# A change to a kernel

A Trainium2 kernel in Tile. Each change is traced through the code before it is run; then its result is given, and at the end why.

## The inputs

From the reference program:

~~~python
kernel_name = 'mk_conv_preact_d4_conv_nchw128_c5f77c'
~~~

The reference program's inputs, by name, type and shape:

~~~text
x: float32 [8, 128, 56, 56]
L0_conv_W_qkv: float32 [128, 384]
L0_conv_b_qkv: float32 [384]
L0_conv_lepe_w: float32 [128, 1, 3, 3]
L0_conv_lepe_b: float32 [128]
L0_conv_W_o: float32 [128, 128]
L0_conv_b_o: float32 [128]
L1_conv_gamma: float32 [128]
L1_conv_beta: float32 [128]
L1_conv_w_in: float32 [256, 128]
L1_conv_b_in: float32 [256]
L1_conv_w_ih: float32 [512, 256]
L1_conv_b_ih: float32 [512]
L1_conv_w_hh: float32 [512, 512]
L1_conv_b_hh: float32 [512]
L1_conv_w_out: float32 [128, 512]
L1_conv_b_out: float32 [128]
L2_conv_w3: float32 [128, 128, 3, 3]
L2_conv_w1: float32 [128, 128]
L2_conv_b: float32 [128, 128]
L3_conv_w1: float32 [128, 128, 3, 3]
L3_conv_w2: float32 [128, 128, 3, 3]
L3_conv_gamma1: float32 [128]
L3_conv_beta1: float32 [128]
L3_conv_mean1: float32 [128]
L3_conv_var1: float32 [128]
L3_conv_gamma2: float32 [128]
L3_conv_beta2: float32 [128]
L3_conv_mean2: float32 [128]
L3_conv_var2: float32 [128]
~~~

## The kernel

This version passes the check below. Parts that the changes do not touch are left out, as marked.

~~~python
import itertools
from contextlib import ExitStack
import ml_dtypes
import numpy as np
import concourse.bass as bass
import concourse.tile as tile
from concourse import mybir
from concourse._compat import with_exitstack
F32 = mybir.dt.float32
I32 = mybir.dt.int32
BF16 = mybir.dt.bfloat16
U32 = mybir.dt.uint32
AF = mybir.ActivationFunctionType
ALU = mybir.AluOpType
AX = mybir.AxisListType
PSUM = bass.MemoryType.PSUM
P = 128
B = 8
HW = 56
NPX = HW * HW
NW = 7
WS = 8
NWIN = NW * NW
WPX = WS * WS
BLK = NW * WPX
NBLK = NPX // BLK
TOPK = 4
# ... lines 28 to 31 left out
HP = PW // 2
SPAN = WS // 2 * HP
# ... lines 34 to 37 left out
TC = 186
LEAD = NCH * TC - NPX
WARM = 56
# ... lines 41 to 44 left out
def conv_stack_kernel(ctx: ExitStack, tc: tile.TileContext, a: dict, out: bass.AP):
    nc = tc.nc
    const = ctx.enter_context(tc.tile_pool(name="const", bufs=1))
    xpool = ctx.enter_context(tc.tile_pool(name="x", bufs=1))
    small = ctx.enter_context(tc.tile_pool(name="small", bufs=2))
    dram = ctx.enter_context(tc.tile_pool(name="dram", bufs=1, space=bass.MemoryType.DRAM))
    X = xpool.tile([P, B, NPX], F32, name="X")
# ... lines 52 to 56 left out
    def load_x(b, lo, hi, engine):
        cols = slice(lo * BLK, hi * BLK)
        engine.dma_start(X[:, b, cols], a["x"][b][:, cols])
# ... lines 60 to 64 left out
    root = const.tile([P, 1], F32, name="root")
# ... lines 66 to 68 left out
    def inv_std(var, n, name):
        sd = small.tile([P, n], F32, name=f"sd_{name}", tag=f"sd{n}")
        nc.scalar.activation(sd, var, AF.Sqrt, bias=eps)
        r = small.tile([P, n], F32, name=f"r_{name}", tag=f"r{n}")
        nc.vector.reciprocal(r, sd)
        return sd, r
    def channel_stats(b, mv, name):
        st = small.tile([P, NBLK, 6], F32, name=f"st_{name}", tag="st")
        for i in range(NBLK):
            nc.vector.bn_stats(st[:, i, :], X[:, b, i * BLK : (i + 1) * BLK])
        nc.vector.bn_aggr(mv, st.rearrange("p i s -> p (i s)"))
    def group_stats(mean, var, n, psum, tag, name):
        pm = psum.tile([P, n], F32, name=f"pm_{name}", tag=tag)
        nc.tensor.matmul(pm, gavg, mean, start=True, stop=True)
        gm = small.tile([P, n], F32, name=f"gm_{name}", tag=f"gm{n}")
        nc.vector.tensor_copy(gm, pm)
        d = small.tile([P, n], F32, name=f"d_{name}", tag=f"d{n}")
        nc.vector.tensor_sub(d, mean, gm)
        e = small.tile([P, n], F32, name=f"e_{name}", tag=f"e{n}")
# ... lines 88 to 91 left out
        return gm, d, pv
    def group_norm(b, psum, tag, name, mv=None):
        if mv is None:
            mv = small.tile([P, 2], F32, name=f"mv_{name}", tag="mv")
            channel_stats(b, mv, name)
        gm, _, pv = group_stats(mv[:, 0:1], mv[:, 1:2], 1, psum, tag, name)
        _, r = inv_std(pv, 1, name)
        return gm, r
# ... lines 100 to 105 left out
    with ExitStack() as l0:
        c0 = l0.enter_context(tc.tile_pool(name="c0", bufs=1))
        strip = l0.enter_context(tc.tile_pool(name="strip", bufs=2))
        win = l0.enter_context(tc.tile_pool(name="win", bufs=2))
        ps_s = l0.enter_context(tc.tile_pool(name="ps_s", bufs=1, space=PSUM))
        ps_t = l0.enter_context(tc.tile_pool(name="ps_t", bufs=1, space=PSUM))
# ... lines 112 to 141 left out
        vpix = [dram.tile([NWIN + 1, WPX, P], F32, name=f"vpix{i}", tag=f"vpix{i}") for i in range(B)]
# ... lines 143 to 148 left out
                    vimg[k][lo : lo + 2, :, at : at + HP].rearrange("l c x -> c l x"),
                    vrow[0][:, : 2 * HP].rearrange("p (l x) -> p l x", l=2),
                )
        OUTS = 2 * NW
        outs = c0.tile([P, OUTS, WPX], F32, name="outs")
        xw = samp.tile([P, NWIN, WPX], F32, name="xw", bufs=1)
        xwf = xw.rearrange("p w x -> p (w x)")
        qs, ks, selrs, v3s, lepes, st1, norms = {}, {}, {}, {}, {}, {}, {}
# ... lines 157 to 163 stand in the diff
            return pool.tile(shape, dtype, name=name, tag=tag)
        def store(wait, engine, dst, src):
            if wait:
                later.append(lambda: nc.gpsimd.dma_start(dst, src))
            else:
                engine.dma_start(dst, src)
        def measure(b):
            st = norms[b] = {}
            mv = small.tile([P, 2], F32, name=f"mv0_{b}", tag="mv0", bufs=3)
            stt = small.tile([P, NBLK, 6], F32, name=f"st0_{b}", tag="st0", bufs=3)
            def stats(i):
                nc.vector.bn_stats(stt[:, i, :], X[:, b, i * BLK : (i + 1) * BLK])
# ... lines 176 to 180 left out
            def mean_end():
                st["gm"] = small.tile([P, 1], F32, name=f"gm0_{b}", tag="gm0", bufs=4)
                nc.vector.tensor_copy(st["gm"], st["pm"])
                d = small.tile([P, 1], F32, name=f"d0_{b}", tag="d0")
                nc.vector.tensor_sub(d, mv[:, 0:1], st["gm"])
                st["e"] = small.tile([P, 1], F32, name=f"e0_{b}", tag="e0")
                nc.vector.tensor_mul(st["e"], d, d)
                nc.vector.tensor_add(st["e"], st["e"], mv[:, 1:2])
            def var_mm():
                st["pv"] = psum([P, 1], f"pv0_{b}")
                nc.tensor.matmul(st["pv"], gavg, st["e"], start=True, stop=True)
            def first_root():
                sd = small.tile([P, 1], F32, name="sd0", tag="sd1")
# ... lines 194 to 200 stand in the diff
                y = st["r"] = small.tile([P, 1], F32, name=f"r0_{b}", tag="r0", bufs=4)
                nc.vector.tensor_scalar(v, st["pv"], EPS, None, ALU.add)
                nc.vector.tensor_scalar(t.bitcast(I32), v.bitcast(I32), 1, None, ALU.logical_shift_right)
                nc.vector.tensor_scalar(
                    y.bitcast(I32), t.bitcast(I32), -1.0, float(0x5F3759DF), ALU.mult, ALU.add
                )
                for c in (3.0, 12.0, 768.0):
# ... lines 208 to 213 stand in the diff
            xm = samp.tile([P, NWIN], F32, name=f"xm_{b}", tag="xm", bufs=1)
            first = samp.tile([P, NWIN, WPX], F32, name="vp_first", tag="kT") if b == 0 else None
            kT = samp.tile([P, NWIN, WPX], F32, name=f"kT_{b}", tag="kT")
            ks[b] = kT
            def normalise(i, scalar=False):
                dst = xw[:, i * NW : (i + 1) * NW, :].rearrange("p j (a c u v) -> p a c u j v", a=2, c=2, u=4)
                src = X[:, b, i * BLK : (i + 1) * BLK].rearrange("p (u a j v c) -> p a c u j v", u=4, a=2, v=4, c=2)
                for k in itertools.product(range(2), range(2)):
                    to, x = dst[:, k[0], k[1]], src[:, k[0], k[1]]
                    if scalar:
                        nc.scalar.activation(to, x, AF.Identity, bias=st["off"], scale=st["r"])
                    else:
                        nc.vector.tensor_scalar(to, x, st["gm"], st["r"], ALU.subtract, ALU.mult)
            def sums(i):
                wins = slice(i * NW, (i + 1) * NW)
                nc.vector.tensor_reduce(xm[:, wins], xw[:, wins, :], AX.X, ALU.add)
# ... lines 230 to 237 left out
            def keys_end(i):
                dst = kT[:, i * NW : (i + 1) * NW, :].rearrange("p w x -> p (w x)")
                nc.scalar.activation(dst, st["pk", i], AF.Identity, bias=bqkv[:, 1:2])
            def image_mm(i):
                st["pv", i] = psum([P, 4 * WS // 2, NW, WS // 2], f"pvt_{b}_{i}")
                x = xw[:, i * NW : (i + 1) * NW, :].rearrange("p j (s v) -> p s j v", v=WS // 2)
                nc.tensor.matmul(st["pv", i], wvi, x, start=True, stop=True)
            def image_end(i):
                t = vrow[(b * NBLK + i) % 2]
                to = t.rearrange("p (s x) -> p s x", s=4)[:, :, :SPAN].rearrange("p s (u x) -> p s u x", x=HP)
                nc.scalar.activation(
                    to[:, :, :, : HP - 1], st["pv", i].rearrange("p (s u) j v -> p s u (j v)", s=4),
# ... lines 250 to 265 left out
            def pixels_end(n):
# ... lines 267 to 270 left out
                else:
                    t = vps[(b * NW + n) % 2]
# ... lines 273 to 276 left out
                if n < NW - 1:
# ... lines 278 to 280 left out
                else:
                    nc.scalar.copy(mixed(t[:WPX, :1]), straight(pv[:WPX, :1]))
                    store(b, nc.sync, vpix[b][w0], t[:WPX, 0, :])
# ... lines 284 to 287 left out
            def means_end():
                st["qk"] = []
                for s, (mul, bias) in enumerate(((QSCALE / WPX, bqs), (1.0 / WPX, bqkv[:, 1:2]))):
                    t = samp.tile([P, NWIN], F32, name=f"qkw_{b}_{s}", tag=f"qkw{s}", bufs=1)
                    nc.vector.tensor_scalar(t, st["pw"][:, s], mul, bias, ALU.mult, ALU.add)
                    st["qk"].append(t)
# ... lines 294 to 296 left out
            def route_end():
# ... lines 298 to 303 left out
                sel = samp.tile([NWIN, TOPK], I32, name=f"sel_{b}", tag="sel", bufs=1)
                nc.vector.tensor_scalar(sel, topi[:, :TOPK], float(NWIN - 1), None, ALU.min)
                selrs[b] = samp.tile([1, NWIN * TOPK], I32, name=f"selr_{b}", tag="selr")
# ... lines 307 to 317 left out
        def queries(b, i):
            st = {}
            def mm():
                st["pq"] = psum([P, BLK], f"pq_{b}_{i}")
                nc.tensor.matmul(st["pq"], wqkv[:, :P], xwf[:, i * BLK : (i + 1) * BLK], start=True, stop=True)
            def end():
                q = qs[b, i] = strip.tile([P, NW, 2, WPX], F32, name=f"q_{b}_{i}", tag="q", bufs=2)
                for h in range(2):
                    nc.scalar.activation(
                        q[:, :, h], st["pq"].rearrange("p (j x) -> p j x", x=WPX), AF.Identity,
                        bias=qbias[:, h : h + 1], scale=qscale[:, h : h + 1],
                    )
            return fill(mm, end)
        def neighbours(b, i):
            t = strip.tile([P, MID, SPAN], F32, name=f"v3_{b}_{i}", tag="v3", bufs=1)
            flat = vimg[b % 2].rearrange("l (c g) x -> (l c) g x", g=MID)
            for k in range(4):
                at = (i * WS // 2 + k // 2) * HP + k % 2
                n = min(SPAN, HP * HP - at)
                nc.gpsimd.dma_start(t[k * CL : (k + 1) * CL, :, :n], flat[:, :, at : at + n])
            v3s[b, i] = t
        def depthwise(b, i):
            st, odd = {}, (b * NBLK + i) % 2
            def mm():
                t = v3s.pop((b, i))
                pl = st["pl"] = psum([P, 4, 8, 4, 4], f"plep_{b}_{i}")
                part = list(t.ap[0])
                for m in range(4):
                    for g in range(4):
                        n = 4 * g + m
                        patch = bass.AP(t.tensor, t.offset + n * SPAN, [part, [4, NW], [HP, 4], [1, 4]])
                        nc.tensor.matmul(
                            pl[g * CL : (g + 1) * CL, m, odd : odd + NW], wlep[:, n, :], patch, start=True, stop=True,
                        )
            def end():
                nc.vector.memset(st["pl"][:, :, (1 - odd) * NW], 0.0)
                t = lepes[b * NBLK + i] = strip.tile([P, 4, 4, CL], F32, name=f"lep_{b}_{i}", tag="lep")
                nc.vector.transpose(
                    t.rearrange("p m n r -> p (m n r)"), st["pl"].rearrange("p m j u v -> p (m j u v)")
                )
                if (b, i) != (B - 1, NBLK - 1):
                    later.append(lambda: neighbours(*divmod(b * NBLK + i + 1, NBLK)))
            return fill(mm, end, True)
        def join(p):
# ... lines 362 to 368 stand in the diff
        def project(b, i):
            st, cols = {}, slice(i * BLK, (i + 1) * BLK)
            def mm():
                st["py"] = psum([P, 2, 2, 4, HW // 2], f"py_{b}_{i}")
                at = (b * NBLK + i) % 2 * NW
                x = outs[:, at : at + NW].rearrange("p j (s v) -> p s j v", v=WS // 2)
                nc.tensor.matmul(st["py"].rearrange("p a c u (j v) -> p (a c u) j v", v=WS // 2), wo, x, start=True, stop=True)
            def end():
                x = X[:, b, cols].rearrange("p (u a x c) -> p a c u x", u=4, a=2, c=2)
                for k in itertools.product(range(2), range(2)):
                    to, y = x[:, k[0], k[1]], st["py"][:, k[0], k[1]]
                    nc.vector.scalar_tensor_tensor(to, y, bo2, to, ALU.add, ALU.add)
                later.append(lambda: nc.gpsimd.dma_start(xkeep[b][:, cols], X[:, b, cols]))
            return fill(mm, end)
        def measured(b, i):
            if i == 0:
                st1[b] = small.tile([P, NBLK, 6], F32, name=f"st1_{b}", tag="st1")
            nc.vector.bn_stats(st1[b][:, i, :], X[:, b, i * BLK : (i + 1) * BLK])
            if i == NW - 1:
                nc.vector.bn_aggr(mv1[:, b, :], st1[b].rearrange("p i s -> p (i s)"))
        wins, pairs = {}, {}
# ... lines 390 to 392 left out
        def loaded(src, engine):
            return nc.values_load_multi_w_load_instructions(
                src, engines=[engine], min_val=0, max_val=NWIN - 1,
                skip_runtime_bounds_check_because="indices of maxima over 49 values, clamped to 48",
            )[1]
        def chosen(W, t, engine):
            if (engine, W, t) not in known:
                b, w = divmod(W, NWIN)
                if engine == mybir.EngineType.Activation:
                    at = selrs[b].rearrange("p (w t) -> p w t", t=TOPK)[:, w : min(w + 8, NWIN), t]
                    known.update(((engine, W + k, t), v) for k, v in enumerate(loaded(at, engine)))
                else:
                    vs = loaded(selrs[b][0:1, w * TOPK : min(w + 4, NWIN) * TOPK], engine)
                    known.update(((engine, W + k // TOPK, k % TOPK), v) for k, v in enumerate(vs))
            return known[engine, W, t]
        def gather(W):
            for W in (W, W + 1):
                b, w = divmod(W, NWIN)
                i, j = divmod(w, NW)
                kw = win.tile([P, TOPK, WPX], F32, name=f"ks_{W}", tag="ks", bufs=5)
                for t in range(TOPK):
                    at = chosen(W, t, mybir.EngineType.Pool)
                    nc.gpsimd.tensor_copy(kw[:, t : t + 1, :], ks[b][:, bass.ds(at, 1), :])
                wins[W] = dict(kw=kw.rearrange("p t x -> p (t x)"), qm=qs[b, i][:, j])
        def section(W, c):
            return 4 * (W % RING) + 2 * c + 1
        def fetch(p, last=None):
            for W, t in itertools.product((2 * p, 2 * p + 1), range(TOPK)):
                if last is not None and last != ((W % 2, t) == (1, TOPK - 1)):
                    continue
                h = (t % 2) * WPX
                engine, kind = {0: (nc.scalar, ET.Activation), 2 * TOPK - 1: (nc.gpsimd, ET.Pool)}.get(
                    W % 2 * TOPK + t, (nc.sync, ET.SP))
                dma = engine.dma_start(
                    ring[h : h + WPX, section(W, t // 2), :],
                    vpix[W // NWIN][bass.ds(chosen(W, t, kind), 1)].rearrange("o x c -> (o x) c"),
                )
                if kind == ET.Pool:
                    continue
                dma.then_inc(landed[W % RING], 16)
                tc.no_tile_sem_insts.add(dma.ins.name)
# ... lines 434 to 440 stand in the diff
                w = wins[2 * p + o]
# ... lines 442 to 453 stand in the diff
            nc.gpsimd.tensor_tensor(halves[:, :, :, 1], nmax, halves[:, :, :, 0], ALU.subtract)
        def flip(p):
            t = pairs[p]["flip"] = psum([P, 2, P], f"flip_{p}", BF16)
            for o in range(2):
                nc.tensor.transpose(t[:, o, :], halves[:, o].rearrange("p g c -> p (g c)"), ident)
        def flipped(p):
            t = pairs[p]["nm"] = win.tile([P, 2, P], BF16, name=f"nm_{p}", tag="nm", bufs=1)
            nc.scalar.copy(t, pairs[p]["flip"])
        def shifted(p):
            s_ = pairs[p]
            s_["t"] = [ps_t.tile([P, 2, 2, P], F32, name=f"t_{p}_{g}", tag=f"t{g}") for g in range(4)]
            for g in range(4):
                r = slice(g * CL, g * CL + 2)
                nc.tensor.matmul(
                    s_["t"][g], ones[r],
                    s_["nm"][r].rearrange("p (o c) q -> p o c q", c=1).broadcast_to((2, 2, 2, P)),
                    start=True, stop=False, skip_group_check=True,
                )
            for o in range(2):
                w = wins.pop(2 * p + o)
                for c in range(2):
                    for g in range(4):
                        h = slice(g * CL, (g + 1) * CL)
                        nc.tensor.matmul(
                            s_["t"][g][:, o, c], w["kw"][h, c * P : (c + 1) * P],
                            w["qm"][h].rearrange("p h x -> p (h x)"),
                            start=False, stop=(o == 1 and c == 1), skip_group_check=True,
                        )
            s_["e"] = []
        def exponentials(p, g):
            s_ = pairs[p]
            s_["e"].append(win.tile([P, 2, 2, P], F32, name=f"e_{p}_{g}", tag="e", bufs=6))
            nc.scalar.activation(s_["e"][g], s_["t"][g], AF.Exp)
        def values(p):
            s_ = pairs[p]
            flat = ring.rearrange("p s c -> p (s c)")
            for W in (2 * p, 2 * p + 1):
                nc.tensor.wait_ge(landed[W % RING], 16 * (TOPK - W % 2) * (W // RING + 1))
            po = s_["po"] = psum([P, 2, 4, 2, MID], f"po_{p}")
            for o in range(2):
                for h in range(2):
                    for c in range(2):
                        for g in range(4):
                            at = (section(2 * p + o, c) - h) * P + 2 * g + h
                            mm = nc.tensor.matmul(
                                po[g * CL : (g + 1) * CL, h, :, o], flat[:, at : at + 8 * CL - 7 : 8],
                                s_["e"][g][:, o, c, h * WPX : (h + 1) * WPX], start=(c == 0), stop=(c == 1),
# ... lines 501 to 503 left out
        def turned(p):
            s_ = pairs[p]
            t = s_["turned"] = win.tile([P, 2, 4, CL], F32, name=f"turned_{p}", tag="turned", bufs=1)
            nc.vector.transpose(t.rearrange("p h k r -> p (h k r)"), s_["po"].rearrange("p h k o x -> p (h k o x)"))
        def divide(p):
            t = pairs[p]["turned"]
            part, at = list(t.ap[0]), t.offset
            den = bass.AP(t.tensor, at + 16, [part, [CL, 4], [4 * CL - 16, 2]])
# ... lines 512 to 525 stand in the diff
            return made[make, b]
        def job(ready, due, get, scalar=False, size=ONE, name=None, behind=()):
            jobs.append((due, ready, len(jobs), get, scalar, size, name, behind))
        def hook(p, f):
            hooks.setdefault(p, []).append(f)
        def pair_of(b, w):
            return (b * NWIN + w) // 2
        order = l0.enter_context(ExitStack())
        order.enter_context(tc.manual_schedule(engines={ET.PE, ET.Activation, ET.DVE, ET.Pool}))
# ... lines 535 to 539 left out
        nc.scalar.activation(root, eps, AF.Sqrt)
        warm(3, BLK)
        warm(4, P)
        stats, mean, var = made[measure, 0] = measure(0)
# ... lines 544 to 549 left out
        nc.vector.tensor_scalar(bqs, bqkv[:, 0:1], QSCALE, None, ALU.mult)
        nc.vector.tensor_scalar(qscale, hmask, QSCALE, None, ALU.mult)
        nc.vector.tensor_scalar(qbias, hmask, bqs, None, ALU.mult)
        _, keys, image, pixels, means, route, normalise, sums = made[preparation, 0] = preparation(0)
        for i in (1, 3, 5):
            normalise(i, True)
        for f, i in ((normalise, 0), (normalise, 2), (sums, 0), (sums, 1), (normalise, 4), (sums, 2), (sums, 3),
                     (normalise, 6), (sums, 4), (sums, 5), (sums, 6), (once(measure, 1)[0], 0),
                     (once(measure, 1)[0], 1)):
# ... lines 559 to 561 left out
        run(means)
        pixels[0][0]()
        run(route)
        pixels[0][1]()
        run(queries(0, 0))
        for i in range(2, 4):
            once(measure, 1)[0](i)
        for f in (image[0], image[1], *pixels[1:]):
# ... lines 570 to 583 stand in the diff
            nc.tensor.matmul(t, wo, lbv, start=True, stop=True)
            nc.vector.tensor_add(bo2, t, bo)
        hook(0, offset)
        for b in range(B):
# ... lines 588 to 596 stand in the diff
                for i in range(NBLK):
                    hook(max(at[i] - 8, FIRST + i // 2), lambda b=b, i=i: load_x(b, i, i + 1, nc.gpsimd))
            for i in range(4 * (b == 1), NBLK):
                loose.append((at[i] - (b > 1), at[i], 5, lambda b=b, i=i: once(measure, b)[0](i)))
            job(at[-1] + 1, at[-1] + (3 if b == 1 else 5), lambda b=b: once(measure, b)[1], False, LIGHT, ("mean", b))
            job(at[-1] + 2, at[-1] + (4 if b == 1 else 6), lambda b=b: once(measure, b)[2], False, LIGHT,
                ("var", b), [("mean", b)])
            at = [pair_of(b - 1, i * NW) - 5 for i in range(NBLK)]
            if b == 1:
# ... lines 606 to 613 stand in the diff
                job(at[min(i + 1, NBLK - 1)] + 1, due - 1, lambda b=b, i=i: once(preparation, b)[3][i])
            job(at[-1] + 1, due - 2, lambda b=b: once(preparation, b)[4], False, LIGHT, ("means", b))
            job(at[-1] + 2, due - 1, lambda b=b: once(preparation, b)[5], False, LIGHT, ("route", b),
                [("means", b)])
        jobs.sort(key=lambda t: t[:3])
        placed = {}
        plan = {}
        for p in range(FIRST, END + 6):
            ready = [t for t in jobs if t[1] <= p and all(placed.get(k, p) < p for k in t[7])]
            light, long = (next((t for t in ready if t[5] == k), None) for k in (LIGHT, LONG))
            ready = [t for t in ready if t[5] == ONE]
            one = next((t for t in ready if not t[4]), None)
            if long:
                two = long
            else:
                two = next((t for t in ready if t is not one), None)
            if light and two and two[4] and p < light[0]:
                light = None
            plan[p] = (one, two, light)
            for t in filter(None, plan[p]):
                assert p <= t[0], ("late", p, t)
                jobs.remove(t)
                placed[t[6]] = p
        assert not jobs
        weight = dict.fromkeys(range(FIRST - 1, END + 6), 0)
        for b, i in itertools.product(range(B), range(NBLK)):
# ... lines 640 to 648 stand in the diff
            p = min(range(lo, min(hi, END + 5) + 1), key=lambda p: (weight[p], p))
            weight[p] += n
            hook(p, f)
        weights = []
        def fetch_gates():
            t = samp.tile([P, NWIN, WPX], F32, name="w_gates", tag="kT").rearrange("p w x -> p (w x)")
            weights.extend((t[:, : KH * RH].rearrange("p (k h) -> p k h", h=RH),
                            t[:, KH * RH : (KH + KI) * RH].rearrange("p (k h) -> p k h", h=RH)))
# ... lines 657 to 660 left out
            nc.sync.dma_start(weights[2], a["w_in_t"])
            nc.sync.dma_start(weights[3], a["w_out_t"].rearrange("(k p) o -> p k o", p=P))
        hook(pair_of(B - 1, 2 * NW), fetch_gates)
        hook(END - 8, fetch_ends)
        cut = 0
        for k, (name, n) in enumerate(VECTORS):
            hook(END // 2 + k, lambda name=name, n=n, cut=cut: nc.gpsimd.dma_start(
                vecs[:, cut : cut + n], a["L1_conv_" + name].rearrange("(c p) -> p c", p=P)))
            cut += n
# ... lines 670 to 679 stand in the diff
            later.clear()
        def every(fs):
            for f in fs:
                f()
        def rest():
            every(tails)
            tails.clear()
        def root_table(p):
            if p == END - 1:
                nc.scalar.activation(root, eps, AF.Sqrt)
# ... lines 690 to 702 stand in the diff
                    acts[f"exp{g}"] = lambda g=g: exponentials(p + 1, g)
# ... lines 704 to 711 stand in the diff
                acts["gather"] = lambda: gather(2 * p + 6)
            if one:
                acts.update(one=one[0], end1=one[1])
            if two:
                acts.update(two=two[0], end2=two[1])
            if light:
                acts.update(light=light[0], lit=light[1])
            longer = plan[p][1] and plan[p][1][5] == LONG
            for name in (LONGER if longer else SHORT).split():
                if name in acts:
                    slot = dict(one="two", two="one").get(name, name) if longer else name
                    begun.append(SLOTS.get(slot, SLOTS["tails"]))
                    acts[name]()
# ... lines 725 to 732 left out
        for _ in range(n):
            nc.tensor.matmul(t, gavg, gavg, start=True, stop=True)
    with ExitStack() as l1:
        c1 = l1.enter_context(tc.tile_pool(name="c1", bufs=1))
        pre = ExitStack()
        ps_1 = pre.enter_context(tc.tile_pool(name="ps_1", bufs=1, space=PSUM))
        whh, wih, win_t, wout = weights
        at = np.cumsum([0] + [n for _, n in VECTORS])
# ... lines 741 to 750 left out
        gm, d, pv = group_stats(mean, var, B, ps_1, "pa", "l1")
# ... lines 752 to 756 left out
        nc.vector.tensor_reduce(mu, t, AX.X, ALU.add)
        nc.vector.tensor_scalar(mu, mu, 1.0 / B, None, ALU.mult)
        ctr = keep.tile([P, B], F32, name="ctr")
        nc.vector.scalar_tensor_tensor(ctr, sd, mu, gm, ALU.mult, ALU.add)
# ... lines 761 to 767 left out
        nc.vector.tensor_reduce(vb, vr, AX.X, ALU.add)
        nc.vector.tensor_scalar(vb, vb, 1.0 / B, None, ALU.mult)
        sdb, rb = inv_std(vb, 1, "l1b")
        nc.scalar.activation(root, sdb, AF.Tanh)
        nc.vector.tensor_mul(rb, rb, gamma)
        scl = keep.tile([P, B], F32, name="scl")
        nc.vector.tensor_scalar(scl, r, rb, None, ALU.mult)
# ... lines 775 to 777 left out
        ps_r = fast.enter_context(tc.tile_pool(name="ps_r", bufs=1, space=PSUM))
        ps_a = fast.enter_context(tc.tile_pool(name="ps_a", bufs=1, space=PSUM))
        NC = NCH * B
# ... lines 781 to 786 left out
        def pieces(t):
            c = 0 if t >= LEAD else 1
            at = c * TC + t - LEAD
            return c, X[:, :, at : at + (NCH - 1 - c) * TC + 1 : TC].rearrange("p b c -> p c b")
        CHUNK = 32
        cuts = list(range(0, TC, CHUNK)) + [TC]
        own_, rest = X[:, 0, : TC - LEAD], X[:, 0, TC - LEAD :].rearrange("p (c t) -> p c t", t=TC)
        tiles = [rest[:, :, lo:hi] for lo, hi in zip(cuts, cuts[1:])]
        tiles.insert(-1, own_[:, : cuts[-2] - LEAD])
        tiles.append(own_[:, cuts[-2] - LEAD :])
# ... lines 797 to 804 left out
        def centred(s):
            xn = row.tile([P, 2, NCH, B], F32, name=f"xn_{s}", tag="xn")
            for t in range(2):
# ... lines 808 to 814 left out
                nc.gpsimd.tensor_tensor(
                    xn[:, t, c:], xn[:, t, c:],
                    scl.rearrange("p (o b) -> p o b", o=1).broadcast_to((P, NCH - c, B)), ALU.mult,
                )
            return xn
        def shrunk(s, xn):
            inp = row.tile([P, KI, 2, NC], F32, name=f"inp_{s}", tag="inp")
            pis = []
            for m in range(KI):
                pi = ps_a.tile([P, 2, NCH, B], F32, name=f"pi_{s}_{m}", tag=f"pi{m}")
                nc.tensor.matmul(pi, win_t[:, m * P : (m + 1) * P], xn, start=True, stop=True)
                pis.append(pi.rearrange("p t c b -> p t (c b)"))
# ... lines 827 to 869 left out
        def step(s, g, prev, hs):
            ps = [ps_r.tile([P, 2, NC], F32, name=f"ps_{s}_{f}", tag=f"ps{f}") for f in range(2)]
            def mm(f, ks):
                for i in range(2):
                    m = 2 * f + i
                    for k in ks:
                        nc.tensor.matmul(
                            ps[f][:, i], whh[:, k, m * P : (m + 1) * P],
# ... lines 878 to 880 left out
            def end(f, n):
                v = row.tile([P, 2, NC], F32, name=f"v_{s}_{f}", tag=f"v{f}")
                for i in range(0, 2, n):
                    to = hs[f][:, s % 2, i : i + n].rearrange("p k c b -> p k (c b)")
                    x = g[:, 2 * f + i : 2 * f + i + n]
                    if prev:
                        nc.vector.tensor_tensor(v[:, i : i + n], ps[f][:, i : i + n], x, ALU.add)
                        x = v[:, i : i + n]
                    nc.scalar.activation(to, x, AF.Tanh)
# ... lines 890 to 907 left out
        with tc.manual_schedule(engines={ET.PE, ET.Activation, ET.DVE, ET.Pool}):
            END = WARM + TC
# ... lines 910 to 917 left out
            for s in range(0, END, 2):
# ... lines 919 to 922 left out
                if more:
                    ahead = shrunk(s + 2, xn)
# ... lines 925 to 931 left out
                if more:
                    inp, d, nxt = ahead, differences(s + 2, ahead), gates(s + 2)
# ... lines 934 to 973 left out
        while part.shape[1] > held.shape[1]:
            half = part.shape[1] // 2
            out_ = part[:, :half] if half > held.shape[1] else held
            nc.gpsimd.tensor_tensor(out_, part[:, :half], part[:, half:], ALU.mult)
            part = out_
        nc.scalar.activation(root, prev[1][:, 1, 1, 0, 0:1], AF.Sqrt, bias=eps, scale=0.0)
        fast.close()
    between.close()
    def convolutions(held=None):
        with ExitStack() as l2:
            c2 = l2.enter_context(tc.tile_pool(name="c2", bufs=1))
            few = l2.enter_context(tc.tile_pool(name="few", bufs=2))
# ... lines 986 to 1019 left out
            class Norm:
# ... lines 1021 to 1025 left out
                def stats(self, i):
                    if not self.known:
                        nc.vector.bn_stats(self.st[:, i, :], X[:, self.b, i * BLK : (i + 1) * BLK])
# ... lines 1029 to 1033 left out
                def mean_end(self):
                    self.gm = few.tile([P, 1], F32, name=f"gm_{self.name}", tag="gm2")
                    nc.vector.tensor_copy(self.gm, self.pm)
                    self.e = few.tile([P, 1], F32, name=f"e_{self.name}", tag="e2")
                    nc.vector.tensor_sub(self.e, self.mv[:, 0:1], self.gm)
# ... lines 1039 to 1043 left out
                def root(self):
# ... lines 1045 to 1049 left out
                def normal(self, cs):
# ... lines 1051 to 1053 left out
                    nc.vector.tensor_scalar(
                        pads[self.b % 2][:, lo:hi, 1 : 1 + HW],
                        X[:, self.b, (lo - 1) * HW : (hi - 1) * HW].rearrange("p (u v) -> p u v", v=HW),
                        self.gm, self.r, ALU.subtract, ALU.mult,
# ... lines 1058 to 1085 left out
            def add(n):
                b, i = divmod(n, NBLK)
                cols = slice(i * BLK, (i + 1) * BLK)
                nc.vector.scalar_tensor_tensor(
                    X[:, b, cols], pcs.pop(n).rearrange("p u v -> p (u v)"), bsum, X[:, b, cols], ALU.add, ALU.add
                )
            def transformed(name):
# ... lines 1093 to 1098 left out
                def first():
                    dve.tensor_scalar(at[:, 0], g[:, 0], 0.25, None, ALU.mult)
                    dve.tensor_copy(at[:, 5], g[:, 2])
                return u, [
# ... lines 1103 to 1106 left out
                    lambda: dve.scalar_tensor_tensor(at[:, 4], g[:, 2], 4.0, g[:, 0], ALU.mult, ALU.add),
                    lambda: dve.scalar_tensor_tensor(at[:, 3], g[:, 1], 2.0, at[:, 4], ALU.mult, ALU.add),
                    lambda: dve.scalar_tensor_tensor(at[:, 4], g[:, 1], -2.0, at[:, 4], ALU.mult, ALU.add),
                    lambda: (dve.tensor_scalar(at[:, 1:3], at[:, 1:3], -1.0 / 6, None, ALU.mult),
                             dve.tensor_scalar(at[:, 3:5], at[:, 3:5], 1.0 / 24, None, ALU.mult)),
# ... lines 1112 to 1121 left out
            def judge():
                ones = few.tile([P, 1], F32, name="ones")
                worst = few.tile([P, 1], F32, name="worst")
                def gather():
                    nc.vector.memset(ones, 1.0)
                    nc.vector.tensor_reduce(worst, held, AX.X, ALU.min)
# ... lines 1128 to 1131 left out
                return gather, count
            mv3 = few.tile([P, B, 2], F32, name="mv3", bufs=1)
            st3 = few.tile([P, NBLK, 6], F32, name="st3", bufs=1)
            def stats3(b, i):
                nc.vector.bn_stats(st3[:, i, :], X[:, b, i * BLK : (i + 1) * BLK])
# ... lines 1137 to 1142 left out
            def scales(gm, sd, lo, hi):
                r, off = rs[:, lo:hi], offs[:, lo:hi]
                nc.vector.reciprocal(r, sd)
                nc.vector.tensor_tensor(off, gm, r, ALU.mult)
                nc.vector.tensor_scalar(off, off, -1.0, None, ALU.mult)
                nc.vector.tensor_scalar(shs[:, lo:hi], off, bn[1][1], None, ALU.add)
# ... lines 1149 to 1153 left out
            def six(dst, src, func, bias, scale):
                rows = lambda t: t.rearrange("p k (r t) -> p k r t", t=H4)
                nc.scalar.activation(dst[:, 1:5], src, func, bias=bias, scale=scale)
                to, of = rows(dst), rows(src)
                nc.scalar.activation(to[:, 0, :, 1:], of[:, 3, :, : H4 - 1], func, bias=bias, scale=scale)
                nc.scalar.activation(to[:, 5, :, : H4 - 1], of[:, 0, :, 1:], func, bias=bias, scale=scale)
            def part3(k):
                return parts3[k % 2][:, :, : (CUT[k + 1] - CUT[k]) * H4]
            def normal3(b, k):
                cols = slice((CUT[k] - 1) * HW, (CUT[k + 1] - 1) * HW)
                six(part3(k), X[:, b, cols].rearrange("p (x k) -> p k x", k=4), AF.Identity,
# ... lines 1165 to 1168 left out
            with ExitStack() as order:
# ... lines 1170 to 1179 left out
                norms[0].root()
# ... lines 1181 to 1184 left out
                nc.vector.tensor_reduce(bsum, bmat, AX.X, ALU.add)
                for i in range(1, NBLK):
                    norms[1].stats(i)
                for n in range(B * NBLK):
                    b, i = divmod(n, NBLK)
                    if i == 0 and b + 2 <= B:
                        norms.append(Norm((b + 2) % B, f"l2_{b + 2}"))
# ... lines 1192 to 1196 left out
                    if i == 2:
                        then.var_mm()
                        then.root()
# ... lines 1200 to 1212 left out
                    if b + 1 == B and i == 3:
                        scales(then.gm, then.sd, 0, 1)
                    if b + 1 == B and i in (4, 5):
                        normal3(0, i - 4)
                    if b + 1 < B:
                        for c in {3: (0, 1), 4: (2,), 6: (3, 4)}.get(i, ()):
# ... lines 1219 to 1228 left out
                    if i == 0 and b in (1, 3):
                        weights.append(transformed(f"w{(b + 1) // 2}c_t"))
# ... lines 1231 to 1241 left out
            for i in range(2):
# ... lines 1243 to 1245 left out
                edges.append(e)
            def column_sums(v, lo, img, name, last=nc.vector, quick=False):
# ... lines 1248 to 1256 left out
                def inner():
                    nc.vector.tensor_tensor(fg, img[:, 0:4:3], img[:, 2:6:3], ALU.subtract)
                    nc.vector.scalar_tensor_tensor(ab, img[:, 1:3], -4.0, img[:, 3:5], ALU.mult, ALU.add)
                    last.tensor_tensor(at[1], ab[:, 1], ab[:, 0], ALU.add)
                    last.tensor_tensor(at[2], ab[:, 1], ab[:, 0], ALU.subtract)
                def ends():
                    for k, m in ((3, 2.0), (4, -2.0)):
                        nc.vector.scalar_tensor_tensor(at[k], ce[:, 0], m, ce[:, 1], ALU.mult, ALU.add)
                    nc.vector.scalar_tensor_tensor(at[0], fg[:, 0], 4.0, ce[:, 1], ALU.mult, ALU.add)
                    nc.vector.scalar_tensor_tensor(at[5], ce[:, 0], -4.0, fg[:, 1], ALU.mult, ALU.subtract)
                return outer, inner, ends
            def products(u, v, i, name):
                pc = []
                for pair in ((1, 3), (2, 4), (0, 5)):
                    bank = ps_w.tile([P, 2, 256], F32, name=f"{name}_{pair[0]}", tag="pw")[:, :, : RB * H4]
                    pc.append(bank)
# ... lines 1273 to 1283 left out
            def outputs(m, c, name, between):
# ... lines 1285 to 1291 left out
                nc.vector.scalar_tensor_tensor(w[:, 1], d[:, 1], 8.0, d[:, 0], ALU.mult, ALU.add)
                nc.vector.scalar_tensor_tensor(at[:, 2], s[:, 1], 4.0, s[:, 0], ALU.mult, ALU.add)
                nc.vector.scalar_tensor_tensor(at[:, 1], d[:, 1], 2.0, d[:, 0], ALU.mult, ALU.add)
# ... lines 1295 to 1297 left out
            class Rest:
# ... lines 1299 to 1301 left out
                def mean_end(self):
                    self.gm, self.e = (few.tile([P, B - 1], F32, name=f"{k}_rest", bufs=1) for k in "ge")
                    nc.vector.tensor_copy(self.gm, self.pm)
                    nc.vector.tensor_sub(self.e, mv3[:, 1:, 0], self.gm)
# ... lines 1306 to 1310 left out
                def root(self):
                    sd = few.tile([P, B - 1], F32, name="sd_rest", bufs=1)
                    nc.scalar.activation(sd, self.pv, AF.Sqrt, bias=eps)
                    scales(self.gm, sd, 1, B)
# ... lines 1315 to 1321 left out
            def block(u, v, i, name, small=lambda: None, first=None):
                m = products(u, v, i, name)
                small()
# ... lines 1325 to 1333 left out
            def layer3(b, begin):
                more, rest = b + 1 < B, Rest()
                for i in range(NB):
                    name = f"pc3a_{b}_{i}"
                    small = {2: rest.mean_mm, 3: rest.var_mm}.get(i) if b == 0 else None
                    y = block(ua, va, i, name, small or (lambda: None), begin.get(i))
                    def relu(i=i, y=y, name=name):
# ... lines 1341 to 1345 left out
                        waiting.append(ends)
# ... lines 1347 to 1354 left out
                for i in range(NB):
                    name = f"pc3b_{b}_{i}"
                    y = block(ub, vb, i, name)
                    def affine(i=i, y=y, name=name):
# ... lines 1359 to 1373 left out
                        for h in range(n):
                            part(h)
                            waiting.append(lambda h=h: residual(h))
# ... lines 1377 to 1416 left out
def sequential_rnn(tc, a, X, c1, win_t, wih, whh, wout, bine, bg, bout, ctr, scl):
    nc = tc.nc
    with ExitStack() as st:
        seq = st.enter_context(tc.tile_pool(name="seq", bufs=1))
        row = st.enter_context(tc.tile_pool(name="seqrow", bufs=2))
        ps_r = st.enter_context(tc.tile_pool(name="sps_r", bufs=1, space=PSUM))
# ... lines 1423 to 1425 left out
def _sequential_rnn(tc, a, X, c1, row, ps_r, ps_h, ps_a, win_t, wih, whh, wout, bine, bg, bout, ctr, scl):
# ... lines 1427 to 1487 left out
    def recur(i, between):
        u = next(uid)
        todo = list(between)
        every = HW / max(1, len(todo))
# ... lines 1492 to 1525 left out
def _layouts(inputs):
    g = {k: np.asarray(v) for k, v in inputs.items()}
    ch = np.arange(P)
    one = np.float32
# ... lines 1530 to 1537 left out
        (ty, py), (tx, px) = divmod(y + dy, 2), divmod(x + dx, 2)
# ... lines 1539 to 1586 left out
~~~

## The check

Each version is built for the chip and then run in the instruction-level simulator with its race detector on. The run must end, and the outputs must be finite and agree with the reference within bounds. A version can fail by a data race, a semaphore race, a deadlock, NaN or inf, wrong values, a read of memory that it has not written, or a refusal by the build. The simulator fills memory that was never written with NaN and refuses most reads of bytes that still belong to an earlier tile. Tile gives a tile its slot at its first write; tiles of one tag take their slots in the order in which the code first writes them, while other ready work may be reordered; a deadlock over slots is found when the kernel is built.

## Change 1, to the kernel above

~~~diff
--- before.py
+++ after.py
@@ -157,7 +157,7 @@
         later, tails = [], []
         def fill(pe, end=None, scalar=False):
             return pe, end or (lambda: None), scalar
-        banks = itertools.cycle([(ps, f"{k}{g}") for k, ps in (("s", ps_s), ("t", ps_t)) for g in range(4)])
+        banks = itertools.cycle([(ps_s, "s0"), (ps_s, "s1")] + [(ps_t, f"t{g}") for g in range(4)])
         begun = []
         def psum(shape, name, dtype=F32):
             pool, tag = begun[-1] if begun else next(banks)
@@ -194,7 +194,7 @@
                 nc.scalar.activation(sd, st["pv"], AF.Sqrt, bias=eps)
                 st["r"] = small.tile([P, 1], F32, name="r0_0", tag="r0", bufs=4)
                 nc.vector.reciprocal(st["r"], sd)
-                st["off"] = small.tile([P, 1], F32, name="off", tag="off", bufs=1)
+                st["off"] = small.tile([P, 1], F32, name="off0", tag="off")
                 nc.vector.tensor_scalar(st["off"], st["gm"], st["r"], -1.0, ALU.mult, ALU.mult)
             def var_end():
                 v, t = (small.tile([P, 1], F32, name=f"nr{k}_{b}", tag=f"nr{k}") for k in range(2))
@@ -208,6 +208,8 @@
                     nc.vector.scalar_tensor_tensor(t, y, v, y, ALU.mult, ALU.mult)
                     nc.vector.scalar_tensor_tensor(y, t, -c, y, ALU.add, ALU.mult)
                 nc.vector.tensor_scalar(y, y, -1.0 / 8192, None, ALU.mult)
+                st["off"] = small.tile([P, 1], F32, name=f"off_{b}", tag="off")
+                nc.vector.tensor_scalar(st["off"], st["gm"], y, -1.0, ALU.mult, ALU.mult)
             return stats, fill(mean_mm, mean_end), fill(var_mm, var_end if b else first_root)
         def preparation(b):
             st = norms.pop(b)
@@ -362,7 +364,7 @@
             to = pairs[p]["ot"].rearrange("p k h (q c) -> p k (h q) c", c=FEW)
             for s in sorted({2 * p // NW, (2 * p + 1) // NW}):
                 x = lepes[s][:, :, p - s * NW // 2].rearrange("p m (k c) -> p k m c", c=FEW)
-                nc.gpsimd.tensor_tensor(to, to, x, ALU.add)
+                nc.vector.tensor_tensor(to, to, x, ALU.add)
         def back(p):
             to = outs[:, 2 * p % OUTS : 2 * p % OUTS + 2].rearrange("p o (k x) -> p k o x", k=4)
             nc.vector.transpose(to, pairs.pop(p)["ot"].rearrange("p k h c -> p k (h c)"))
@@ -434,7 +436,7 @@
                 tc.add_to_no_dep_group(f"rows{W}", dma.ins)
         def scores(p):
             s_ = pairs[p] = dict(
-                s=[ps_s.tile([P, 2, TOPK * WPX], F32, name=f"s_{p}_{g}", tag=f"s{g}") for g in range(4)],
+                s=[ps_s.tile([P, 2, 2, TOPK * WPX], F32, name=f"s_{p}_{k}", tag=f"s{k}") for k in range(2)],
                 nmax=win.tile([P, 2, 4], F32, name=f"nmax_{p}", tag="nmax"),
             )
             for o in range(2):
@@ -442,12 +444,13 @@
                 for g in range(4):
                     h = slice(g * CL, (g + 1) * CL)
                     nc.tensor.matmul(
-                        s_["s"][g][:, o, :], w["qm"][h].rearrange("p h x -> p (h x)"), w["kw"][h],
+                        s_["s"][g // 2][:, g % 2, o], w["qm"][h].rearrange("p h x -> p (h x)"), w["kw"][h],
                         start=True, stop=True,
                     )
-        def maxima(p, g):
+        def maxima(p, k):
             s_ = pairs[p]
-            nc.vector.tensor_reduce(s_["nmax"][:, :, g], s_["s"][g], AX.X, ALU.max, negate=True)
+            to = s_["nmax"][:, :, 2 * k : 2 * k + 2].rearrange("p o g -> p g o")
+            nc.vector.tensor_reduce(to, s_["s"][k], AX.X, ALU.max, negate=True)
         def halve(p):
             nmax = pairs[p]["nmax"]
             nc.gpsimd.tensor_copy(halves[:, :, :, 0], nmax)
@@ -512,14 +515,14 @@
             rden = win.tile([P, 4, 2, 1], F32, name=f"rden_{p}", tag="rden", bufs=1)
             nc.vector.reciprocal(rden.rearrange("p k h c -> p k (h c)"), den)
             v = bass.AP(t.tensor, at, [part, [CL, 4], [4 * CL + 16, 2], [1, 16]])
-            ot = pairs[p]["ot"] = win.tile([P, 4, 2, 16], F32, name=f"ot_{p}", tag="ot", bufs=2)
+            ot = pairs[p]["ot"] = win.tile([P, 4, 2, 16], F32, name=f"ot_{p}", tag="ot", bufs=1)
             nc.vector.tensor_tensor(ot, v, rden.broadcast_to((P, 4, 2, 16)), ALU.mult)
         def run(f):
             for part in f[:2]:
                 part()
         END, FIRST = B * NWIN // 2, -3
         LIGHT, ONE, LONG = range(3)
-        made, jobs, hooks, fixed, loose = {}, [], {}, [], []
+        made, jobs, hooks, early, loose = {}, [], {}, {}, []
         def once(make, b):
             if (make, b) not in made:
                 made[make, b] = make(b)
@@ -570,14 +573,14 @@
             run(f)
         nc.scalar.activation(root, eps, AF.Exp)
         SLOTS = dict(values=(ps_s, "s0"), flip=(ps_t, "t2"), one=(ps_t, "t0"), two=(ps_t, "t1"),
-                     light=(ps_s, "s2"), tails=(ps_s, "s1"))
+                     light=(ps_s, "s1"), tails=(ps_s, "s1"))
         def second():
             run(queries(0, 1))
             run(image[2])
         hook(-1, lambda: tails.append(second))
         for i in range(3, NBLK):
             job(-1, min(pair_of(0, (i - 2) * NW) + 1, 2 * i), lambda i=i: image[i], True)
-        hook(-1, lambda: neighbours(0, 0))
+        hook(-2, lambda: neighbours(0, 0))
         def offset():
             nc.vector.tensor_add(lbv, lb, bqkv[:, 2:3])
             t = psum([P, 1], "pbo")
@@ -588,9 +591,9 @@
             for i in range(NBLK):
                 q, last = pair_of(b, i * NW), pair_of(b, i * NW + NW - 1)
                 if b or i > 1:
-                    job(max(pair_of(b, i * NW - NW - 1) - 1, -1), q - 3, lambda b=b, i=i: queries(b, i))
-                job(q + 1, q + 1, lambda b=b, i=i: depthwise(b, i), True, LONG)
-                job(last + 3, last + 5, lambda b=b, i=i: project(b, i), name=("project", b, i))
+                    job(max(q - 5, -1), q - 5 + (i < 4 and not b), lambda b=b, i=i: queries(b, i))
+                job(q, q, lambda b=b, i=i: depthwise(b, i), True, LONG)
+                job(last + 1, last + 4, lambda b=b, i=i: project(b, i), name=("project", b, i))
         for b in range(1, B):
             at = [FIRST + 1] * NBLK if b == 1 else [pair_of(b - 2, 0) + 2 * i - 1 for i in range(NBLK)]
             if b > 1:
@@ -606,8 +609,8 @@
                 at = [max(t, 4 + 3 * i // 2) for i, t in enumerate(at)]
             due = pair_of(b, 0) - 4
             for i in range(NBLK):
-                fixed.append((at[i], 7, lambda b=b, i=i: once(preparation, b)[6](i)))
-                loose.append((at[i], min(at[i] + 2, at[-1]), 6, lambda b=b, i=i: once(preparation, b)[7](i)))
+                early.setdefault(at[i] + 1, []).append(lambda b=b, i=i: once(preparation, b)[6](i, True))
+                loose.append((at[i] + 1, min(at[i] + 3, at[-1] + 1), 6, lambda b=b, i=i: once(preparation, b)[7](i)))
                 job(at[i] + 1, due, lambda b=b, i=i: once(preparation, b)[1][i])
                 job(at[i] + 1, due if i < 2 else pair_of(b, i * NW) - 10,
                     lambda b=b, i=i: once(preparation, b)[2][i], True)
@@ -640,9 +643,6 @@
             p = placed["project", b, i]
             weight[p] += 7
             loose.append((p + 1, p + 1 + (b < B - 1), 5, lambda b=b, i=i: measured(b, i)))
-        for p, n, f in fixed:
-            weight[p] += n
-            hook(p, f)
         for b, (name, n) in itertools.product(range(1, B), (("mean", 9), ("var", 13), ("means", 5), ("route", 10))):
             weight[placed[name, b]] += n
         for lo, hi, n, f in sorted(loose, key=lambda t: t[0]):
@@ -670,10 +670,10 @@
         at = 2 + KI
         ih, hh = vecs[:, at : at + KH], vecs[:, at + KH : at + 2 * KH]
         hook(END // 2 + 10, lambda: nc.vector.tensor_add(bg, ih, hh))
-        SHORT = """fetch0 scores shifted gather join max0 max1 values exp0 max2 exp1 max3 halve ahead one light two flip exp2
-            root back turned divide end1 exp3 flipped lit hooks tails end2 fetch1"""
-        LONGER = """fetch0 scores shifted gather join max0 max1 values exp0 max2 exp1 max3 halve ahead two exp2 root back
-            turned divide end2 flip light one exp3 flipped lit hooks tails end1 fetch1"""
+        SHORT = """fetch0 early scores shifted gather max0 values exp0 max1 exp1 halve ahead one light two flip exp2
+            root turned divide join back end1 exp3 flipped lit hooks tails end2 fetch1"""
+        LONGER = """fetch0 early scores shifted gather max0 values exp0 max1 exp1 halve ahead two exp2 root
+            turned divide end2 join back flip light one exp3 flipped lit hooks tails end1 fetch1"""
         def ahead(p):
             for f in later:
                 f()
@@ -690,13 +690,13 @@
         for p in range(FIRST, END + 6):
             one, two, light = (t and t[3]() for t in plan[p])
             acts = {
-                "ahead": lambda: ahead(p), "hooks": lambda: every(hooks.get(p, ())), "tails": rest,
+                "ahead": lambda: ahead(p), "hooks": lambda: every(hooks.get(p, ())), "tails": rest, "early": lambda: every(early.get(p, ())),
             }
             if 0 <= p + 2 < END:
                 acts.update(scores=lambda: scores(p + 2), halve=lambda: halve(p + 2), flip=lambda: flip(p + 2),
                             flipped=lambda: flipped(p + 2))
-                for g in range(4):
-                    acts[f"max{g}"] = lambda g=g: maxima(p + 2, g)
+                for k in range(2):
+                    acts[f"max{k}"] = lambda k=k: maxima(p + 2, k)
             if 0 <= p + 1 < END:
                 acts["shifted"] = lambda: shifted(p + 1)
                 for g in range(4):
@@ -704,8 +704,8 @@
             if 0 <= p < END:
                 acts.update(values=lambda: values(p), root=lambda: root_table(p), turned=lambda: turned(p),
                             divide=lambda: divide(p))
-            if 0 <= p - 2 < END:
-                acts.update(join=lambda: join(p - 2), back=lambda: back(p - 2))
+            if 0 <= p < END:
+                acts.update(join=lambda: join(p), back=lambda: back(p))
             if p >= 0 and p + 2 < END:
                 acts.update(fetch0=lambda: fetch(p + 2, False), fetch1=lambda: fetch(p + 2, True))
             if p + 3 < END:
~~~

### Trace

1. The diff, in order.
 - `banks`: eight one-bank tags become s0, s1, t0 to t3.
 - `off`: tag "off" takes the pool's bufs=2, and `var_end` now writes `off_{b}`.
 - `join`: the add moves from Pool to DVE.
 - `scores`/`maxima`: four score tiles become two of [P,2,2,256], and the maxima are two reductions.
 - `ot`: bufs 2 to 1.
 - `fixed` becomes `early`.
 - SLOTS: light moves from s2 to s1.
 - `neighbours(0, 0)`: hook -1 to -2.
 - Jobs: queries, depthwise and project get new windows.
 - Preparation: normalise moves to `early` at at[i]+1 on ScalarE, and `sums` moves to a window from at[i]+1 to min(at[i]+3, at[-1]+1).
 - SHORT/LONGER: `early` comes near the front, max2 and max3 go, and join and back follow divide for the same p.

2. Do the score tiles fit PSUM and obey the bank rules? 2·2·256·4 = 4096 bytes, two banks per tag. Two such tags plus four t banks make eight. `s_["s"][g // 2][:, g % 2, o]` puts g % 2 in a bank of its own, and each matmul output is 1024 bytes inside that bank. The Trainium skill's PSUM page warns that different row tiles may not write one bank together; here each bank has a single row tile g.

3. Is the reduction's shape right? The input [P, g, o, 256] reduces to [P, g, o]. The output `rearrange("p o g -> p g o")` of nmax columns 2k to 2k+1 has the same order, and k = 0, 1 fill all four columns.

4. Can s0 or s1 lock up? For s0: scores(p+2), then max0 reads, `values` writes po, `turned` reads, and the next p's scores follow. For s1: scores, max1, light, lit, hooks and tails. Each reader is issued before the next writer in both strings. The bodies of the hidden setup runs are not printed, so the six-tag cycle there stays unjudged.

5. Does join(p) find its inputs? Depthwise of strip s runs at exactly floor(7s/2), as a LONG job, and LONGER has `end2 join back`. Pair 0 needs strip 0 (p=0), and pair 3 needs strips 0 and 1 (p=3). `ot` is read by back(p) before the next divide, so one buffer serves. Both join operands are in SBUF, which VectorE may use.

6. Can `back` overwrite `outs` before project reads it? Strip s+2 starts at last+4, where LONGER places back before `one`. A project placed at last+4 would read overwritten windows. Running the planner by hand puts project(0,0) at 4, (0,1) at 7, (0,4) at 19, (0,6) at 25 and (1,3) at 39: at most two pairs after last, so the limit is not reached on these trips.

7. Is xw still needed when `early` overwrites it? queries(b-1, i) runs at q-5 and normalise(b, i) at (q-5)+1, at the front of the next pair. For b=1, at is raised to 4, 5, 7, 8, 10, 12, 16, also after queries. Keys and image jobs become ready at at[i]+1, in the same p but after `early`. `off_b` is written by var_end, long before it is needed.

8. Are the sums finished before `means`? `means_end` scales `st["pw"]` by 1.0/WPX and QSCALE/WPX, so its matmul consumes the window sums `xm`; the matmul lines are left out, but no other source of window sums is printed. For strip 6, lo = at[6]+1 and hi = min(at[6]+3, at[6]+1) = at[6]+1. So sums(6) is hooked at exactly at[-1]+1. The unchanged line `job(at[-1] + 1, due - 2, ... LIGHT, ("means", b))` makes means ready in that same pair. Both strings put `light` before `lit hooks`. Before the change, sums ended by at[-1].

9. Does the planner ever place means there? For b=1, at[6]+1 = 17, where depthwise(0,5) is LONG and scalar. `if light and two and two[4] and p < light[0]` defers means to 18, its due. So b=1 escapes.

10. For b=2: at = 19, 23, 26, 30, 33, 37, 40, so at[6]+1 = 41, and means is due at 43. LONG jobs lie at 38 and 42, not 41. The other light jobs are mean(3), ready 36 and due 40, and var(3), ready 37 and due 41. Could var take 41? The preceding pairs, run by due date:
 - 33: queries(1,4), image 3.
 - 34: pixels 3, keys 4.
 - 35: project(1,2), LONG.
 - 36: image 4 alone as `two`, scalar, so mean(3) is deferred.
 - 37: queries(1,5), no `two`; mean(3) placed.
 - 38: pixels 4, LONG; var deferred.
 - 39: project(1,3), keys 5 (not scalar); var(3) placed.
 - 40: queries(1,6), image 5.
 - 41: pixels 5 and 6 become ready, due 44, ahead of keys 6 (45) and image 6 (60). Both slots are non-scalar.

 Nothing defers the light job, so means(2) is placed at 41.

11. The effect at p=41: `light` issues the means matmul on xm_2, while `sums(6)`, which writes xm_2[:, 42:49], is issued later in the hooks. Tile orders conflicting accesses as the code writes them, so the sum is held behind the read, never ahead of it. `xm` has tag "xm", bufs=1: those seven columns still hold xm_1's values, and xm_2 has never written them. No other printed write covers them.

12. The remaining places. neighbours(0,0) at -2 needs images 0 and 1, both run before the loop. neighbours(0,2) is issued at p=4, and image 3 goes at p=-1. Query slots: q(i) lands no earlier than q-5, after `shifted` of strip i-2's last pair in that iteration.

13. Weighing: the PSUM regrouping, the moved join and the single `ot` buffer hold up. The moved `sums` does not: from b=2 the means matmul reads seven columns of xm_2 that still belong to xm_1. The plan is fixed when the kernel is built, so this occurs on every schedule. If the stale bytes were let through, routing would use wrong means; with the check refusing bytes of an earlier tile, the forecast is a refused read first.

Verdict before the run: it reads memory that it has not written, or goes out of bounds (chance of passing: 6 in 100).

### Result

The version read memory that it had not written, or went out of bounds.

~~~text
RuntimeError: Attempt to read data for sbuf tensor xm_2_4071 (id: 341) accessed memory that's potentially conflicting with
  - xm_1_1479 (line 216, id: 146)
~~~

## Trying a fix

Steps 8 to 11 found it: the message's xm_2_4071 is the xm_2 read by means(2) at pair 41 before sums(6), and xm_1_1479, from line 216, is the one-buffer tag's earlier tile. A repair can make means ready one pair later, as its sums now are.

~~~diff
--- before.py
+++ after.py
@@ -616,5 +616,5 @@
                     lambda b=b, i=i: once(preparation, b)[2][i], True)
                 job(at[min(i + 1, NBLK - 1)] + 1, due - 1, lambda b=b, i=i: once(preparation, b)[3][i])
-            job(at[-1] + 1, due - 2, lambda b=b: once(preparation, b)[4], False, LIGHT, ("means", b))
+            job(at[-1] + 2, due - 2, lambda b=b: once(preparation, b)[4], False, LIGHT, ("means", b))
             job(at[-1] + 2, due - 1, lambda b=b: once(preparation, b)[5], False, LIGHT, ("route", b),
                 [("means", b)])
~~~

sums(6) sits in the hooks of at[-1]+1, so means at at[-1]+2 follows it for every b. For odd b that pair equals due - 2, leaving one slot; mean and var of the next image are due earlier, so no light job competes. Route still fits due - 1, and deferring a light job leaves slots one and two unchanged. The remaining risk is a second fault after pair 41, such as a late project reading overwritten outs. Chance of passing: 82 in 100.

The patched version passed the check.

The run confirms that one more pair closes the refused read; the patched version was not run on a chip. The patch cures the fault: every `sums` is now issued before its `means`. It keeps all of change 1. For image 2 it gives up pair 41 for `means`; `route` is in its last pair, 44, with or without the patch: without it, depthwise(1,5) at 42 and image 6 at 43 are scalar and defer it; with it, `means` takes 43. Capping the window of `sums` at at[-1] would not serve strip 6, whose windows are normalised only at at[-1]+1.

## Why change 1 failed

The deciding rule is the check's, a read of bytes still held by an earlier tile, shown by the message. Before the change, sums ended by at[-1] and means became ready at at[-1]+1, so the planner's ready time alone kept them apart; no dependency between the two is declared.

With the patch, means of image 2 is ready at 42. There depthwise(1,5) is LONG and scalar and 42 < 43, so means moves to 43, its due, and route stays at 44, its due. In the failing version, by the code's order, a chip would use image 1's window sums of strip 6 in image 2's routing; not run.

The trace in hindsight. The forecast was right, by the right cause. Steps 8 and 10 decided it: sums(6) forced to 41, means placed at 41, `light` ahead of `hooks`.

Step 13 is false in "from b=2 the means matmul reads": for b=3, at[-1]+1 is 66, where depthwise(2,5) is LONG and scalar, and means, due at 67, is deferred past the sums. Of the images from b=2 on, the trace worked out only b=2; b=3 escapes, as b=1 does by step 9.

Step 8 inferred the read of xm from the scaling in `means_end`, since the matmul is left out; the message confirms the tile. Step 4 left the six-tag setup cycle unjudged; the patched version keeps it and passes, so that doubt closes for the check.

To carry over. When a producer is moved later in a plan, recompute the earliest slot of each consumer job, see that it does not come before the producer's and, where both can share a slot, compare their places in the issue string, for every image, since a deferral can hide the clash in some.
